# A change to a kernel

A Trainium2 kernel in raw Bass. Each change is traced through the code before it is run; then its result is given, and at the end why.

## The inputs

From the reference program:

~~~python
kernel_name = 'mk_flamingo_gated_d4_seqx_r8_a27d3c'
~~~

The reference program's inputs, by name, type and shape:

~~~text
x: float32 [32, 128, 128]
ctx_1024: float32 [32, 128, 128]
mask_BxSxS2_ff0: float32 [32, 128, 128]
mask_BxS2_ik0: int32 [32, 128]
g_xattn: float32 [4]
g_ffn: float32 [4]
L0_xattn_wq: float32 [128, 128]
L0_xattn_bq: float32 [128]
L0_xattn_wk: float32 [128, 128]
L0_xattn_bk: float32 [128]
L0_xattn_wv: float32 [128, 128]
L0_xattn_bv: float32 [128]
L0_xattn_wo: float32 [128, 128]
L0_xattn_bo: float32 [128]
L0_ffn_w1: float32 [512, 128]
L0_ffn_w2: float32 [128, 512]
L1_ffn_w_gate: float32 [512, 128]
L1_ffn_w_up: float32 [512, 128]
L1_ffn_w_down: float32 [128, 512]
L2_xattn_w_q: float32 [128, 128]
L2_xattn_w_kv: float32 [128, 16]
L2_xattn_w_concat: float32 [128, 128]
L2_ffn_switch_w: float32 [128, 8]
L2_ffn_switch_b: float32 [8]
L2_ffn_w1: float32 [8, 128, 512]
L2_ffn_b1: float32 [8, 512]
L2_ffn_w2: float32 [8, 512, 128]
L2_ffn_b2: float32 [8, 128]
L3_xattn_WQ: float32 [128, 128]
L3_xattn_WK: float32 [128, 128]
L3_xattn_WV: float32 [128, 128]
L3_xattn_WO: float32 [128, 128]
L3_ffn_W_exp: float32 [128, 512]
L3_ffn_b_exp: float32 [512]
L3_ffn_up_weights: float32 [9, 256, 2, 2]
L3_ffn_up_bias: float32 [512]
L3_ffn_down_weights: float32 [9, 256, 2, 2]
L3_ffn_W_con: float32 [512, 128]
L3_ffn_b_con: float32 [128]
L3_ffn_down_bias: float32 [128]
~~~

## The kernel

This version passes the check below. Parts that the changes do not touch are left out, as marked.

~~~python
from contextlib import ExitStack
import concourse.bass as bass
from concourse import mybir
ALU = mybir.AluOpType
ACT = mybir.ActivationFunctionType
AX = mybir.AxisListType
F32 = mybir.dt.float32
BF16 = mybir.dt.bfloat16
F16 = mybir.dt.float16
I32 = mybir.dt.int32
P = 128
NT = 32
# ... lines 13 to 17 left out
NQ = NT // QT
NP = NT // 2
HID = 512
NC = HID // P
NE = 8
# ... lines 23 to 29 left out
PART_ROWS = (NE + 1) * REGION
# ... lines 31 to 47 left out
LAST_PHASE = "F3"
ORDER = ["L0", "F0", "L1", "F1", "L2", "F2", "L3", "F3"]
def gated_layers(nc, A, out, q_scratch, v_scratch, o_scratch, slot_in, slot_out):
    phases = ORDER[:ORDER.index(LAST_PHASE) + 1]
    ctx = ExitStack()
    with ctx:
# ... lines 54 to 103 left out
        switch_w = sb("switch_w", [P, NE])
        switch_b = sb("switch_b", [P, NE])
# ... lines 106 to 126 left out
        con_nat = early[:, 0:HID].rearrange("p (n d) -> p n d", d=P)
        moe_w2 = sb("moe_w2", [P, NE, NC, P])
        con_bias = sb("con_bias", [P, 2, P])
# ... lines 130 to 132 left out
        up_row = sb("up_row", [1, HID])
        w_down = sb("w_down", [P, NC, P])
        quant_src = [bf_up[:, i // 2, i % 2, :] for i in range(4)] + [w_down[:, :, :].rearrange("p c d -> p (c d)")]
# ... lines 136 to 200 left out
        gate = sb("gate", [P, NT])
# ... lines 202 to 219 left out
        def shared_name(name):
            phase, _, signal = name.partition("_")
            if phase in ("a", "L1", "F3") and signal in ("xn", "xt", "xe"):
                return "tile_" + signal, {"a": 0, "L1": NQ, "F3": NQ + NT}[phase]
# ... lines 224 to 229 left out
            if name in ("a_qp", "F3_hp"):
                return "tile_proj", (phase == "F3") * 2 * NQ
            if phase in ("F0", "F1"):
                return "bit_" + signal, (phase == "F1" and signal != "hm") * NT
            return name, 0
        def S(name):
            name = shared_name(name)[0]
            if name not in s:
                s[name] = sem(name)
            return s[name]
# ... lines 240 to 246 left out
        def live(u, n=NT):
            return not isinstance(u, int) or 0 <= u < n
        def each_tile(eng, body, lead=1, tail=1, n=NT, loop_from=LOOP_FROM):
            for t in range(-lead, loop_from):
                body(t, t % 2)
            loop_to = n - max(2, 2 * ((lead + 1) // 2))
            with eng.Fori(loop_from, loop_to - 1, 2) as i:
                body(i, 0)
                body(i + 1, 1)
            for t in range(loop_to, n + tail):
                body(t, t % 2)
        def tile_of(buf, t):
            return buf[:, bass.ds(t * P, P)]
        def column(buf, t):
# ... lines 261 to 267 stand in the diff
        NORMS = {"F0": 0, "L1": NT, "F1": 2 * NT, "L2": 3 * NT, "L3": 4 * NT, "F3": 5 * NT}
        SIZES_FROM, SCALES_IN, QUANTISED_FROM = 9, 15, 17
        CON_AT, DOWN_FROM = 9, 12
        TENSOR_BETWEEN = {12: range(-X_LEAD, -5), 13: (-5,), 14: (-4, -3)}
        SCALAR_BETWEEN = {11: range(-X_LEAD, -6), 12: (-6, -5), 13: (-4, -3)}
        R_XT, R_HOT, R_RANK, R_ROW = 7, 10, 11, 12
        ROUTE_BEFORE = {-2: NT + 2, 5: NT + 3, 6: NT + 4, 7: NT + 5, 8: NT + 6, 9: NT + 7, 11: NT + 8}
        SECOND_TABLE_FROM, TRANSPOSED_AT, MASKS_FROM = 12, 13, 16
        RETURN_FROM = 30
        LAST_HEAD = {NS - 10: range(-X_LEAD, -6), NS - 6: (-6,), NS - 5: (-5,), NS - 4: (-4,), NS - 3: (-3,)}
        def first_of(quad_no):
            return quad_no % (NQ // PARTS) == 0
        def slots_before(part, i):
            return (part * NS_PART - i + OUT_RING - 1) // OUT_RING
# ... lines 282 to 285 left out
        def iterations(layer):
            return range(-1 - PROJECT if layer == "L0" else -X_LEAD, NT + (R_ROW - QT + 1 if layer == "L2" else ATT[layer]["lag"]))
        def quad_done(t, after):
            return (t - after) // QT if (t - after) % QT == 0 and 0 <= (t - after) // QT < NQ else None
# ... lines 290 to 294 left out
        def xt_bank(layer, u):
            return bank[5 if layer == "F0" and u < 3 else 6]
        def rows_in(slot):
            way, n = slot % WAYS, slot // WAYS
            return (f"q_out_slot_in{way}" if way < 2 else f"st_v_slot_in{way - 2}"), 16 * (NQ // 2 + n)
        def weights_in(slot):
            way, n = slot % WAYS, slot // WAYS
            return ((f"L0_oo_slot_w{way}", 16 * (NT // 2 + n)) if way < 2 else
                    (f"L0_v_slot_w{way - 2}", 16 * (NQ // 2 + n)))
        def rows_out(slot):
            return f"G_back{slot % OUT_RING}", 16 * (slot // OUT_RING)
        def bit_pairs(layer):
            return NP if layer == "F1" else 0
# ... lines 308 to 312 left out
        def _(sp):
            tok = "b s d -> s b d"
            def layer0_weight(i, name):
                sp.dma_start(l0_nat[:, i, :], A[name]).then_inc(S("w_l0"), 16)
            def chunk_load(c):
                first, last = CHUNKS[c]
                b, columns = slice(QT * first, QT * last), slice(QT * first * P, QT * last * P)
                sp.dma_start(x[:, columns].rearrange("p (b d) -> p b d", d=P),
                             A["x"][b].rearrange(tok)).then_inc(S(f"chunk_in{c}"), 16)
                if c == 0:
                    layer0_weight(2, "L0_xattn_wv")
                    layer0_weight(1, "L0_xattn_wk")
                    layer0_weight(3, "L0_xattn_wo")
                sp.dma_start(context[:, columns].rearrange("p (b d) -> p b d", d=P),
                             A["ctx_1024"][b].rearrange(tok)).then_inc(S(f"ctx_in_o_back{c}"), 16)
            layer0_weight(0, "L0_xattn_wq")
            for c in range(4):
# ... lines 330 to 345 stand in the diff
                                 A["L2_xattn_w_kv"][:, i * DH:(i + 1) * DH].unsqueeze(1).broadcast_to([P, NH, DH])
                                 ).then_inc(S("w_att"), 16)
                sp.dma_start(l2_wo[:, :], A["L2_xattn_w_concat"]).then_inc(S("w_att"), 16)
                sp.dma_start(l3_wq[:, :], A["L3_xattn_WQ"]).then_inc(S("w_att"), 16)
# ... lines 350 to 362 stand in the diff
                    u = t - 2
                    if live(u):
                        wait(sp, "t_on", u + 1)
                        sp.dma_start(o_scratch[u].rearrange("h i d -> i h d"),
                                     o_tok[:, u % 2, :].rearrange("i (h d) -> i h d", d=DH)
                                     ).then_inc(S(f"L0_oo_slot_w{u % 2}"), 16)
                    u = t - 3
                    if live(u):
                        wait(sp, f"L0_oo_slot_w{u % 2}", 16 * (u // 2 + 1))
                        past(sp, "t_ot", u - 3)
                        sp.dma_start(o_back[:, u % 4, :], o_scratch[u].rearrange("h (r c) d -> (h r) (c d)", r=8)
                                     ).then_inc(S(f"ctx_in_o_back{u % 4}"), 16)
                    c = quad(t, 8)
# ... lines 376 to 379 left out
                    if c is not None:
                        past(sp, "t_xt", c - 1)
                        sp.wait_ge(S(f"q_out_slot_in{c % 2}"), 16 * (c // 2 + 1))
# ... lines 383 to 386 left out
                    if c is not None:
                        past(sp, "t_pv", 2 * (QT * c - QT))
                        sp.wait_ge(S(f"st_v_slot_in{c % 2}"), 16 * (c // 2 + 1))
                        sp.dma_start(vals[:, c % 2 * QT:c % 2 * QT + QT, :, 0:DH].rearrange("k j h d -> k (j h) d"),
                                     v_scratch[QT * c:QT * c + QT].rearrange("u h i d -> i (u h) d")
                                     ).then_inc(S(f"L0_v_slot_w{c % 2}"), 16)
                    c = t + PROJECT
                    if live(c, NQ):
                        rows = slice(QT * c, QT * c + QT)
                        for n, (scratch, stage, name) in enumerate(((q_scratch, stage_q, "q_out_slot_in"),
                                                                    (v_scratch, stage_v, "st_v_slot_in"))):
                            sp.wait_ge(S("a_qv"), 2 * c + n + 1)
                            past(sp, f"{name}{c % 2}", 16 * (c // 2))
# ... lines 400 to 408 stand in the diff
            sp.wait_ge(S("wq_ready"), 5)
            sp.dma_start(bf_up[:, 0, 0, :], A["L3_ffn_W_exp"]).then_inc(S("w_f3"), 16)
# ... lines 411 to 416 stand in the diff
                for first, last, of in ((0, NE, slice(0, NE)), (NE, NE + 1, slice(NE - 1, NE))):
                    table = expert_w[first:last]
                    sp.dma_start(table[:, :, 0:HID], A["L2_ffn_w1"][of]).then_inc(S("w_table"), 16)
                    sp.dma_start(table[:, :, HID + NC:HID + BW],
                                 A["L2_ffn_b2"][of].unsqueeze(1).broadcast_to([last - first, P, P])
                                 ).then_inc(S("w_table"), 16)
                    for e in range(first, last):
                        sp.dma_start(expert_w[e, :, HID:HID + NC],
                                     A["L2_ffn_b1"][min(e, NE - 1)].rearrange("(c p) -> p c", p=P),
                                     allow_slow_non_contiguous=True).then_inc(S("w_table"), 16)
                sp.wait_ge(S("zero_set"), 1)
                n = ROWS // P // NE
                for i in range(NE):
                    sp.dma_start(expert_rows[i * n * P:(i + 1) * n * P, :].rearrange("(r p) d -> p r d", p=P),
                                 over_blocks(zeros[:, :], n)).then_inc(S("zeroed"), 16)
            if "L2" in phases:
                sp.wait_ge(S("L1_pv"), NT)
            if "F2" in phases:
# ... lines 435 to 445 left out
                for s_no in range(NS):
# ... lines 447 to 457 left out
                    row = sp.value_load(row_int[0:1, s_no:s_no + 1], min_val=part * PART_ROWS,
                                        max_val=(part + 1) * PART_ROWS - P)
                    sp.dma_start(slot_x[:, s_no % RING, :], expert_rows[bass.ds(row, P), :]
# ... lines 461 to 464 left out
                    sp.dma_start(weight_ring[:, s_no % WEIGHT_RING, :],
                                 expert_w[bass.ds(row // REGION - part * (NE + 1), 1)].rearrange("e d f -> (e d) f")
                                 ).then_inc(S(name), 16)
                returned_rows(1)
            done = {"L0": "L0_res", "F0": "F0_res", "L1": "L1_res", "F1": "F1_res", "L2": "L2_res",
                    "F2": "B_res", "L3": "L3_res", "F3": "F3_res"}[LAST_PHASE]
            before = 0
            if LAST_PHASE in ("L0", "L2", "L3"):
                done, before = "t_res", NT * ATT[LAST_PHASE]["number"]
# ... lines 474 to 482 left out
        def _(pool):
# ... lines 484 to 548 left out
            pool.wait_ge(S("a_xn"), NQ)
# ... lines 550 to 552 left out
            def butterfly_weights(n):
                src = A["L3_ffn_down_weights"][STAGES - 1 - n] if n < STAGES else A["L3_ffn_up_weights"][n - STAGES]
                pool.dma_start(bf_w[:, n % 2, :],
                               src.rearrange("k i j -> (k i j)").unsqueeze(0).broadcast_to([P, 1024])
                               ).then_inc(S(f"bf_in{n % 2}"), 16)
            def butterfly_step(k):
# ... lines 559 to 575 left out
                if i < 4:
                    c = i if up else (0, 2, 1, 3)[i]
                    weight = wv[:, c].unsqueeze(1).broadcast_to([P, 2, HID // 2 // w_n, w_n]) if up else wv[:, c]
# ... lines 579 to 597 left out
                pool.tensor_copy(rows[:, :, 1, :], left).then_inc(S("t_na"), 1)
                pool.wait_ge(S("t_na"), done + 3)
                pool.tensor_tensor(rows[:, :, 2, :], left, rows[:, :, 1, :], ALU.subtract).then_inc(S("t_na"), 1)
            n_butterfly = 0
            def butterfly_steps(n, last_stage):
                nonlocal n_butterfly
                for _ in range(n):
                    if n_butterfly < 6 * last_stage:
                        butterfly_step(n_butterfly)
                        n_butterfly += 1
            def down_begins():
                for i in range(2):
                    pool.wait_ge(S(f"q_out_slot_in{i}"), 16 * NQ // 2)
# ... lines 611 to 617 stand in the diff
                butterfly_weights(STAGES)
                butterfly_weights(STAGES + 1)
            def beside_last_attention():
                for v in range(NT):
                    split_maxima(2 * NT, v)
                    if v == 7:
                        norms(6 * NT, 16, 24, keep_scale=True)
                    elif v == 12:
                        norms(6 * NT, 24, NT, keep_scale=True)
                    elif v == 18:
                        norms(7 * NT, 0, 8)
                    elif v > 10:
                        butterfly_steps(3, 2 * STAGES)
                norms(7 * NT, 8, 24)
                norms(7 * NT, 24, NT)
            def quantised_weight(i, operation):
                own, inverse = quant_src[i], quant_inv[:, i:i + 1]
                if i == 0:
                    pool.wait_ge(S("wscale"), 1)
                if operation == 0:
                    link(pool.tensor_scalar(own, own, inverse, MAGIC, ALU.mult, ALU.add))
                elif operation == 1:
                    link(pool.tensor_scalar(own, own, -MAGIC, 1.0, ALU.add, ALU.mult))
# ... lines 641 to 648 stand in the diff
                    pool.wait_ge(S("con_T"), 1)
                if v >= DOWN_FROM:
                    butterfly_steps(3, STAGES)
                if 0 <= v - QUANTISED_FROM < 15:
                    quantised_weight(*divmod(v - QUANTISED_FROM, 3))
            for first, last in ((0, 8), (8, 24), (24, NT)):
                norms(NT, first, last)
            def rounded_F1(stats_before):
                pairs, steps = bit_pairs("F1"), NP + 2
                for j in range(-4, NP):
                    u, v = j + 4, j + 2
                    inv = small[:, j % 2, 8:12]
                    if live(u, NP) or live(v, NP):
                        pool.wait_ge(S("bit_inv"), steps + j + 5)
                    if live(u, NP):
# ... lines 664 to 669 left out
                    if j >= 3 and j % 4 == 3 and j < NP - 1:
# ... lines 671 to 685 left out
            if "F2" in phases:
# ... lines 687 to 693 left out
                def rows_of_quad(c):
                    pool.wait_ge(S("R_cnt"), c + 1)
                    first = starts_0[:, c // (NQ // PARTS), :] if first_of(c) else starts[:, QT, :]
# ... lines 697 to 701 left out
                    if first_of(c + 1):
                        link(pool.tensor_copy(ends[:, c // (NQ // PARTS), :], starts[:, QT, :]))
# ... lines 704 to 716 left out
                for c in range(NQ):
                    norm_of_quad(c)
                    if 1 <= c < NQ - 1:
                        rows_of_quad(c - 1)
                        scatter(c - 1)
                for s_no in range(NS):
# ... lines 723 to 728 left out
                    if s_no == 3:
                        rows_of_quad(NQ - 2)
                    elif s_no == 5:
                        scatter(NQ - 2)
                    elif s_no == 7:
                        rows_of_quad(NQ - 1)
                    elif s_no == 9:
                        scatter(NQ - 1)
# ... lines 737 to 753 left out
        def _(act):
            def row(name):
                return A[name].unsqueeze(0).broadcast_to([P, A[name].shape[0]])
            act.dma_start(gates[:, 0:4], row("g_xattn")).then_inc(S("gates_in"), 16)
            act.dma_start(gates[:, 4:8], row("g_ffn")).then_inc(S("gates_in"), 16)
            act.dma_start(bq_row[:, :], row("L0_xattn_bq")).then_inc(S("bias_in"), 16)
            act.dma_start(bv_row[:, :], row("L0_xattn_bv")).then_inc(S("bias_in"), 16)
            act.dma_start(bo_row[:, :], row("L0_xattn_bo")).then_inc(S("bias_in"), 16)
            act.dma_start(bk_row[:, :], row("L0_xattn_bk")).then_inc(S("bias_in"), 16)
            act.wait_ge(S("gates_in"), 32)
            act.activation(tgate[:, :], gates[:, :], ACT.Tanh).then_inc(S("tgate"), 1)
            def project(c):
                n = c + 1
                if live(n, NQ):
# ... lines 768 to 774 left out
                if live(c, NQ):
# ... lines 776 to 778 left out
                    if c < NQ // 2:
                        act.activation(contextT[:, QT * P * c:QT * P * (c + 1)], bank[2 + c % 2], ACT.Copy
                                       ).then_inc(S("a_ctxT"), 1)
            def attention(layer):
                number, own, lag = ATT[layer]["number"], layer != "L0", ATT[layer]["lag"]
                tiles, quads = number * NT, number * NQ
                own_quads = quads - NQ
                if not own:
                    act.wait_ge(S("one_head"), 1)
                def quad_bank(c):
                    return bank[2] if layer == "L2" and c == 0 else bank[5]
# ... lines 790 to 808 left out
                def iteration(t):
# ... lines 810 to 840 left out
                    u, w = t - lag, t - R_XT
                    if layer == "L2" and live(w):
# ... lines 843 to 847 left out
                    if layer == "L2" and live(w):
# ... lines 849 to 878 left out
            def bit_ffn(layer, gated, steps, next_iteration=None):
                pairs = bit_pairs(layer)
                for j in steps:
                    u = j + 3
                    if live(u, NP):
                        for r in range(2):
                            act.wait_ge(S("bit_hp"), 2 * (pairs + u) + r + 1)
                            if gated:
                                past(act, "bit_hm", 2 * (u - 1) + r + 1)
                                g = act.activation(bit_gate[:, r, :], bank[2 * r], ACT.Silu,
                                                   scale=small[:, u % 2, 12 + r:13 + r])
                            else:
                                past(act, "bit_ht", pairs + u - 1)
                                g = act.activation(bit_hid[:, 2 * (u % 2) + r, :], bank[2 * (u % 2) + r], ACT.Gelu,
                                                   scale=small[:, u % 2, 12 + r:13 + r])
                            g.then_inc(S("bit_ge"), 1)
                    u = j + 5
                    if live(u, NP):
                        past(act, "bit_qx", pairs + u - 1)
                        act.wait_ge(S("norms"), NORMS[layer] + 2 * u + 2)
                        for n in (2 * u, 2 * u + 1):
                            m = act.activation(xn_quad[:, n % 4, :], tile_of(x, n), ACT.Identity,
                                               bias=shift[:, n:n + 1], scale=rstd[:, n:n + 1])
                        m.then_inc(S("bit_xn"), 1)
                    u = j + 4
                    if live(u, NP):
                        act.wait_ge(S("bit_xt"), pairs + u + 1)
                        past(act, "bit_hp", 2 * (pairs + u - 1))
                        act.activation(xqT_bf[:, u % 2, :], xt_bank(layer, u).bitcast(F16)[:, 0:2 * P], ACT.Copy,
                                       bias=-HALF_ZERO).then_inc(S("bit_xe"), 1)
                    v = j + 2
                    if live(v, NP):
                        act.wait_ge(S("bit_ht"), pairs + v + 1)
                        past(act, "bit_yp", pairs + v - 1)
                        act.activation(bit_hidT[:, v % 2, :], bank[4 + v % 2].bitcast(F16)[:, 0:2 * HID], ACT.Copy,
                                       bias=-HALF_ZERO).then_inc(S("bit_he"), 1)
                    if next_iteration is not None and j in SCALAR_BETWEEN:
                        if j == min(SCALAR_BETWEEN):
                            act.wait_ge(S("bit_qx"), 2 * NP)
                        for t in SCALAR_BETWEEN[j]:
                            next_iteration(t)
# ... lines 920 to 927 stand in the diff
                        wait(act, "L1_xt", t + 4)
                        wait(act, "L1_sp", t + 2)
                        act.activation(xnT[:, 1 - p, :], bank[1 - p][:, 0:P], ACT.Copy).then_inc(S("L1_xe"), 1)
                    if live(t + 1):
                        wait(act, "L1_nm", t + 2)
                        wait(act, "L1_tp", t)
                        wait(act, "L1_r", 2 * t)
                        act.activation(hid2[:, 1 - p, 0:P], hid[:, 1 - p, 0:P], ACT.Exp,
                                       bias=small[:, 1 - p, 0:1],
                                       accum_out=small[:, 1 - p, 1:2]).then_inc(S("L1_ex"), 1)
                    if live(t):
                        wait(act, "L1_tp", t + 1)
                        wait(act, "L1_pv", t - 1)
                        act.activation(oT[:, p, :], bank[4 + p][:, 0:P], ACT.Copy).then_inc(S("L1_te"), 1)
                each_tile(act, l1, lead=3)
            if "F1" in phases:
                iteration = attention("L2")
                bit_ffn("F1", True, range(-5, NP), iteration)
            if "L2" in phases:
                for t in range(-2, NT + 2):
                    iteration(t)
            if "F2" in phases:
                last_iteration = attention("L3")
                def routing_weights(part):
                    at = slice(part * NT_PART, (part + 1) * NT_PART)
                    act.wait_ge(S("R_hot"), (part + 1) * NQ // PARTS)
# ... lines 954 to 974 left out
            if "L3" in phases:
# ... lines 976 to 979 left out
            if "F3" in phases:
# ... lines 981 to 996 left out
        def _(pe):
# ... lines 998 to 1005 left out
            def project(c):
                n = c + 1
                if live(n, NQ):
# ... lines 1009 to 1017 left out
                if live(c, NQ):
# ... lines 1019 to 1027 left out
                        m = pe.matmul(bank[7][:, j * P:(j + 1) * P], tile_of(contextT, QT * c + j),
                                      l0_T[:, 2, :], start=True, stop=True)
                    m.then_inc(S("a_qp"), 1)
                if c == 0:
                    for j in range(QT):
                        m = pe.matmul(bank[6][:, j * P:(j + 1) * P], tile_of(contextT, j), l0_T[:, 1, :],
                                      start=True, stop=True)
                    m.then_inc(S("t_kp"), 1)
            def attention(layer):
                number, own = ATT[layer]["number"], layer != "L0"
                lag, masked = ATT[layer]["lag"], layer == "L3"
                tiles, quads = number * NT, number * NQ
                own_tiles, own_quads = tiles - NT, quads - NQ
# ... lines 1041 to 1047 stand in the diff
                    "L0": (None, l0_T[:, 1, :], None, l0_T[:, 3, :]),
                    "L2": (l2_wq[:, :], l2_wkv[:, 0, :], l2_wkv[:, 1, :], l2_wo[:, :]),
                    "L3": (l3_wq[:, :], l3_wkv[:, 0, :], l3_wkv[:, 1, :], l3_wo[:, :])}[layer]
                def group(buf, u, g):
                    at = slice(u % QT * P, u % QT * P + P)
                    rows = slice(HR * g, HR * g + HR)
                    return buf[rows, u // QT % 2, at] if len(buf.shape) == 3 else buf[rows, u // QT % 2, :, at]
                def pair_of_scores(u, g, v, f):
                    if live(u):
                        pe.wait_ge(S("t_q23"), 2 * (quads + u // QT + 1))
                        pe.wait_ge(S("t_q01"), 2 * (quads + u // QT + 1))
                        past(pe, "t_ex", 2 * (tiles + u) + g)
                    if live(v):
# ... lines 1061 to 1115 left out
                def iteration(t):
                    u, w = t - lag, t - R_XT
                    routed = layer == "L2" and live(w)
                    if layer == "L2" and t == -6:
                        pe.wait_ge(S("bit_ge"), 2 * 2 * NP)
                    if layer == "L2" and t == -3:
                        pe.wait_ge(S("bit_hm"), 2 * NP)
                    if layer == "L2" and t == 0:
# ... lines 1124 to 1128 left out
                    if not own and t == -2:
                        pe.wait_ge(S("a_qv"), 2 * NQ)
# ... lines 1131 to 1135 left out
                    if layer == "L2":
# ... lines 1137 to 1142 left out
                            pe.wait_ge(S(f"ctx_in_o_back{u % 4}"), 16 * (u // 4 + 2))
                        past(pe, "t_oe", tiles + u)
                        pe.transpose(bank[7][:, 0:P], o_tok[:, u % 2, :] if own else o_back[:, u % 4, :], ident[:, :]
                                     ).then_inc(S("t_ot"), 1)
                    if routed:
                        pe.wait_ge(S("R_xn"), w + 1)
                        past(pe, "t_oe", done(u))
                        pe.transpose(bank[7][:, 2 * P:3 * P], ring[:, w % ROUTE_RING, 0:P], ident[:, :]).then_inc(S("R_xt"), 1)
                    if live(t + 1):
                        pe.wait_ge(S("t_na"), 4 * (tiles + t + 2))
                        past(pe, "t_nm", tiles + t + 1)
                        past(pe, "t_on", done(t - 1))
                        past(pe, "t_res", done(u))
# ... lines 1156 to 1162 stand in the diff
                        m.then_inc(S("wT"), 1)
                    if not own and t == CON_AT + 1:
                        pe.wait_ge(S("con_T"), 1)
                    c = quad(t, 6)
                    if c is not None:
                        if own:
                            pe.wait_ge(S("t_xn"), own_tiles + QT * (c + 1))
                            past(pe, "t_ve", own_quads + c)
                        else:
                            pe.wait_ge(S(f"L0_q{c % 2}"), 16 * (c // 2 + 1))
                        past(pe, "t_kn", quads + c)
                        for j in range(QT):
                            m = pe.transpose(quad_bank(c)[:, j * P:(j + 1) * P],
# ... lines 1176 to 1197 left out
                        pe.wait_ge(S("t_oe"), tiles + u + 1)
# ... lines 1199 to 1210 left out
                    if routed:
                        pe.wait_ge(S("R_xe"), w + 1)
                        past(pe, "t_oe", done(u + 1))
                        pe.matmul(bank[7][:, P:P + NE], xnT[:, w % 2, :], switch_w[:, :], start=True, stop=True
                                  ).then_inc(S("R_lp"), 1)
                    c = quad_done(t, R_RANK)
                    if layer == "L2" and c is not None:
# ... lines 1218 to 1227 left out
                    if own and c is not None:
# ... lines 1229 to 1233 left out
                        if layer == "L2" and c == 0:
# ... lines 1235 to 1238 left out
            def quantised_weights(layer, gated):
                for i in (0, 1, 2):
                    if i == 1 and not gated:
                        continue
                    n = {("F0", 0): 1, ("F0", 2): 2, ("F1", 0): 3, ("F1", 1): 4, ("F1", 2): 5}[layer, i]
# ... lines 1244 to 1250 left out
            def bit_ffn(layer, gated, steps, next_iteration=None):
                pairs = bit_pairs(layer)
                for j in steps:
                    u = j + 3
                    if live(u, NP):
# ... lines 1256 to 1267 left out
                    if live(v, NP):
# ... lines 1269 to 1277 left out
                    if live(u, NP):
# ... lines 1279 to 1285 left out
                    if live(v, NP):
                        pe.wait_ge(S("bit_hq"), pairs + v + 1)
                        past(pe, "bit_he", pairs + v - 1)
                        for r in range(2):
                            for c in range(NC):
                                at = r * HID + c * P
                                m = pe.transpose(bank[4 + v % 2].bitcast(F16)[:, at:at + P],
                                                 low_halves(bit_hid[:, 2 * (v % 2) + r, c * P:(c + 1) * P]),
                                                 ident_half[:, :])
                        m.then_inc(S("bit_ht"), 1)
                    if next_iteration is not None and j in TENSOR_BETWEEN:
                        for t in TENSOR_BETWEEN[j]:
                            next_iteration(t)
# ... lines 1299 to 1309 stand in the diff
                        wait(pe, "L1_xn", t + 4)
                        wait(pe, "L1_xe", t + 2)
                        pe.transpose(bank[1 - p][:, 0:P], xn[:, 1 - p, :], ident[:, :]).then_inc(S("L1_xt"), 1)
                    if live(t + 2):
                        wait(pe, "L1_xe", t + 3)
                        wait(pe, "L1_sm", t + 1)
                        pe.matmul(bank[2 + p][:, 0:P], xnT[:, p, :], tile_of(contextT, t + 2), start=True,
                                  stop=True).then_inc(S("L1_sp"), 1)
                    if live(t):
                        wait(pe, "L1_ex", t + 1)
                        wait(pe, "L1_te", t - 1)
                        pe.transpose(bank[4 + p][:, 0:P], hid2[:, p, 0:P], ident[:, :]).then_inc(S("L1_tp"), 1)
                    if live(t - 1):
                        wait(pe, "L1_te", t)
                        wait(pe, "L1_res", t - 2)
                        pe.matmul(bank[7 - p][:, 0:P], oT[:, 1 - p, :], tile_of(context, t - 1), start=True,
                                  stop=True).then_inc(S("L1_pv"), 1)
                each_tile(pe, l1, lead=3)
            if "F1" in phases:
                pe.wait_ge(S("L1_res"), NT)
                quantised_weights("F1", True)
                iteration = attention("L2")
                bit_ffn("F1", True, range(-4, NP), iteration)
            if "L2" in phases:
                for t in range(-2, NT + 2):
                    iteration(t)
# ... lines 1336 to 1342 stand in the diff
                    if t == NS_PART:
                        pe.wait_ge(S("R_slots"), 2)
                    if 0 <= t < NS:
                        expert[t] = pe.value_load(expert_int[0:1, t:t + 1], min_val=0, max_val=NE - 1)
                def last_weights():
                    pe.wait_ge(S("mask_f"), 1)
                    pe.wait_ge(S("R_cnt"), NQ)
                    for i in range(1 + HG):
                        m = pe.transpose(bank[7][:, i * NT:(i + 1) * NT], mask_f[:, i * P:(i + 1) * P],
                                         ident[0:NT, 0:NT])
                    m.then_inc(S("wT"), 1)
                pe.wait_ge(S("w_exp"), 16)
                pe.wait_ge(S("R_slots"), 1)
# ... lines 1356 to 1395 left out
            if "L3" in phases:
                for t in range(-2, iterations("L3").stop):
                    last_iteration(t)
            if "F3" in phases:
# ... lines 1400 to 1406 left out
                pe.wait_ge(S("up_row"), 1)
                for c in range(NC):
                    m = pe.matmul(bank[1][:, c:c + 1], up_row[0:1, c * P:(c + 1) * P], ones[0:1, 0:1],
# ... lines 1410 to 1435 left out
        def _(dve):
# ... lines 1437 to 1479 left out
            def project(c):
# ... lines 1481 to 1483 left out
                if live(c, NQ):
                    if c >= NQ // 2:
# ... lines 1486 to 1499 left out
            def attention(layer):
                number, own = ATT[layer]["number"], layer != "L0"
                lag, gate = ATT[layer]["lag"], ATT[layer]["gate"]
                tiles, quads = number * NT, number * NQ
# ... lines 1504 to 1517 left out
                def iteration(t):
                    u, v, w = t - lag, t + 2, t - R_XT
# ... lines 1520 to 1534 left out
                    if live(t + 1):
                        dve.wait_ge(S("t_mt"), tiles + t + 2)
                        past(dve, "t_s2", 2 * (tiles + t))
                        dve.tensor_tensor(nmax_one[:, (t + 1) % 2, :, :], over_blocks(bank[6][:, 3 * P:4 * P].bitcast(BF16)[:, 0:P], HG),
                                          max_row[:, :].unsqueeze(2).broadcast_to([P, HG, P]), ALU.mult
# ... lines 1540 to 1568 left out
                    if live(t - 1):
# ... lines 1570 to 1574 left out
                        dve.tensor_tensor(o_tok[:, (t - 1) % 2, :].rearrange("q (h d) -> q h d", d=DH), sums[:, :, 0:DH],
                                          o_inv[:, :].unsqueeze(2).broadcast_to([P, NH, DH]), ALU.mult
# ... lines 1577 to 1580 left out
                    if live(u):
# ... lines 1582 to 1584 left out
                        dve.scalar_tensor_tensor(out=tile_of(x, u), in0=bank[6][:, 2 * P:3 * P],
                                                 scalar=tgate[:, gate:gate + 1], in1=tile_of(x, u),
                                                 op0=ALU.mult, op1=ALU.add).then_inc(S("t_res"), 1)
                    c = quad_done(t, R_RANK) if layer == "L2" else None
# ... lines 1589 to 1593 left out
                    if layer == "L2" and live(w):
                        dve.wait_ge(S("R_lp"), w + 1)
                        dve.tensor_tensor(logits[:, w // QT % 2, w % QT, :], bank[7][:, P:P + NE], switch_b[:, :], ALU.add
# ... lines 1597 to 1601 left out
                    if layer == "L2" and c is not None:
                        hot_experts(c)
                    if layer == "L2" and t == NT + 2:
                        mask_rows()
                    c = quad_done(t, R_ROW)
                    if layer == "L2" and c is not None:
# ... lines 1608 to 1613 left out
                    if not own and 0 <= i < 5:
                        dve.wait_ge(S("w_quant"), 16 * 5)
                        link(dve.tensor_reduce(quant_sum[:, i:i + 1], quant_src[i], AX.X, ALU.add,
# ... lines 1617 to 1620 left out
            def mask_rows():
# ... lines 1622 to 1624 left out
                dve.tensor_copy(mask_f[:, P:(1 + HG) * P].rearrange("t (b n j) -> t b n j", b=HG, j=HR),
                                mask_f[:, 0:P].rearrange("t (b j) -> t b j", j=HR).unsqueeze(2)
                                .broadcast_to([NT, HG, HG, HR])).then_inc(S("mask_f"), 1)
            def hot_experts(c):
                own, of_quad = logits[:, c % 2, :, :], off_max[:, QT * c:QT * c + QT, :]
                most = quad_m.unsqueeze(2).broadcast_to([P, QT, NE])
# ... lines 1631 to 1639 left out
            def quantised_weights(gated, gate):
# ... lines 1641 to 1645 left out
                for col, i in enumerate((first, first, down, down, other)):
                    if i == down:
                        link(dve.tensor_scalar(ffn_sw[:, col:col + 1], quant_scale[:, i:i + 1], tgate[:, gate:gate + 1],
# ... lines 1649 to 1651 left out
            def bit_ffn(layer, gated, steps):
                pairs = bit_pairs(layer)
                for j in steps:
                    u, v = j + 4, j + 2
                    a, b = live(u, NP), live(v, NP)
# ... lines 1657 to 1662 left out
                    if live(j, NP):
# ... lines 1664 to 1682 left out
                    if live(j, NP):
# ... lines 1684 to 1689 left out
                    if live(j, NP):
# ... lines 1691 to 1706 left out
                            m = dve.tensor_scalar(xq[:, n, :], xn_quad[:, n, :], inv[:, r:r + 1], TO_HALF, ALU.mult,
                                                  ALU.add)
                        m.then_inc(S("bit_qx"), 1)
                    if b:
                        for r in range(2):
                            n = 2 * (v % 2) + r
                            m = dve.tensor_scalar(bit_hid[:, n, :], bit_hid[:, n, :], inv[:, 2 + r:3 + r], TO_HALF,
                                                  ALU.mult, ALU.add)
                        m.then_inc(S("bit_hq"), 1)
            def first_steps(t):
                if "F0" in phases:
                    if t == NT:
                        quantised_weights(False, 4)
# ... lines 1720 to 1727 stand in the diff
            if "L1" in phases:
                def l1(t, p):
                    if live(t + 2):
                        wait(dve, "L1_sp", t + 3)
                        wait(dve, "L1_ex", t + 1)
                        dve.scalar_tensor_tensor(out=hid[:, p, 0:P], in0=bank[2 + p][:, 0:P], scalar=L1_SCALE,
                                                 in1=tile_of(add_mask, t + 2), op0=ALU.mult,
                                                 op1=ALU.add).then_inc(S("L1_sm"), 1)
                    if live(t):
                        wait(dve, "L1_ex", t + 1)
                        dve.reciprocal(small[:, p, 2:3], small[:, p, 1:2]).then_inc(S("L1_r"), 1)
                    if live(t + 2):
                        wait(dve, "L1_sm", t + 3)
# ... lines 1741 to 1757 left out
            if "F1" in phases:
                quantised_weights(True, 5)
                bit_ffn("F1", True, range(-4, NP))
            def slot_table(part, step):
                of_part = slice(part * NS_PART, (part + 1) * NS_PART)
                local = slot_no[0:1, 0:NS_PART]
                if step == 0:
                    dve.wait_ge(S("R_start"), (part + 1) * NQ // PARTS)
# ... lines 1766 to 1780 left out
                elif step == 2:
                    link(dve.tensor_tensor(slot_of, local.unsqueeze(2).broadcast_to([1, NS_PART, NE - 1]),
# ... lines 1783 to 1791 left out
            if "L2" in phases:
                iteration = attention("L2")
                for t in range(iterations("L2").start, NT + 2):
# ... lines 1795 to 1797 left out
            if "F2" in phases:
                def gates_of(part):
# ... lines 1800 to 1803 left out
                    link(dve.tensor_scalar(gate[:, at], route_m[:, 1, at], tgate[:, 6:7], None, ALU.mult))
                    dve.sem_inc(S("R_gate"), 1)
                def last_masks(step):
# ... lines 1807 to 1823 left out
                    else:
                        first, last = KEEP_FROM[step - 3:step - 1]
                        n = last - first
                        link(dve.tensor_tensor(keep_home[step - 3][:, 0:n], ident_blocks[:, :].unsqueeze(1).unsqueeze(1)
                                               .broadcast_to([P, n, HG, HR]),
                                               keep_all[:, 1:1 + HG, first:last].rearrange("p b t -> p t b").unsqueeze(3)
# ... lines 1830 to 1832 left out
                def add_returned(first, last):
                    part = first // NT_PART
                    for t in range(first, last):
# ... lines 1836 to 1838 left out
                        dve.scalar_tensor_tensor(out=x[:, t * P:(t + 1) * P], in0=returned[part][:, at:at + P],
                                                 scalar=gate[:, t:t + 1], in1=x[:, t * P:(t + 1) * P],
# ... lines 1841 to 1868 left out
            if "L3" in phases:
# ... lines 1870 to 1878 left out
            if "F3" in phases:
                dve.wait_ge(S("bf_step"), 12 * STAGES)
                link(dve.tensor_tensor(up_row[:, :], up_row[:, :], bf_up[0:1, STAGES % 2, 1, :], ALU.add))
                dve.sem_inc(S("up_row"), 1)
                link(dve.tensor_tensor(con_bias[:, 0, :], con_bias[:, 0, :], con_bias[:, 1, :], ALU.add))
                link(dve.tensor_scalar(con_bias[:, 0, :], con_bias[:, 0, :], tgate[:, 7:8], None, ALU.mult))
# ... lines 1885 to 1889 left out
                def f3(t, p):
# ... lines 1891 to 1895 left out
                    if live(t):
                        dve.tensor_tensor(tile_of(x, t), tile_of(x, t), con_bias[:, 0, :],
# ... lines 1898 to 1921 left out
~~~

## The check

Each version is built for the chip and then run in the instruction-level simulator with its race detector on. The run must end, and the outputs must be finite and agree with the reference within bounds. A version can fail by a data race, a semaphore race, a deadlock, NaN or inf, wrong values, a read of memory that it has not written, or a refusal by the build. The simulator fills memory that was never written with NaN and refuses most reads of bytes that still belong to an earlier tile. The race detector takes semaphore waits and drains, with what follows from them, as order. Queue order serves between TensorE's matmuls and transposes, except in the row-tile case below; on another engine it does not order a compute instruction's write after an earlier compute instruction's read, whatever the distance. It also counts as data races, when nothing orders them, two engines on one PSUM bank and 32-partition quadrant, reads included; two matmuls from different row tiles of one tiling mode into one bank and quadrant; and two Pool instructions in which different Q7 cores both read or both write the same 16 partitions, the cores being counted from each operand's start partition. A wait on an engine's compute instruction covers its earlier compute instructions. Most reads of SBUF or PSUM bytes last written under another tensor's name are refused, padding included.

## Change 1, to the kernel above

~~~diff
--- before.py
+++ after.py
@@ -261,7 +261,7 @@
             return buf[:, bass.ds(t, 1)]
         def over_blocks(ap, n):
             return ap.unsqueeze(1).broadcast_to([ap.shape[0], n, ap.shape[1]])
-        ATT = {"L0": dict(number=0, gate=0, lag=4), "L2": dict(number=1, gate=2, lag=2),
+        ATT = {"L0": dict(number=0, gate=0, lag=5), "L2": dict(number=1, gate=2, lag=2),
                "L3": dict(number=2, gate=3, lag=2)}
         SPLIT_BY_POOL = ("L0", "L3")
         X_LEAD = 10
@@ -330,16 +330,7 @@
                 chunk_load(c)
             def row(name):
                 return A[name].unsqueeze(0).broadcast_to([P, A[name].shape[0]])
-            def quantised_layers_weight(i):
-                name = ("L0_ffn_w1", "L0_ffn_w2", "L1_ffn_w_gate", "L1_ffn_w_up", "L1_ffn_w_down")[i]
-                if i in (1, 4):
-                    sp.dma_start(quant_src[i], A[name]).then_inc(S("w_quant"), 16)
-                else:
-                    sp.dma_start(quant_src[i].rearrange("p (c d) -> p c d", d=P),
-                                 A[name].rearrange("(c p) d -> p c d", p=P)).then_inc(S("w_quant"), 16)
             def later_weights():
-                for n in range(2):
-                    sp.wait_ge(S(f"q_out_slot_in{n}"), 16 * NQ // 2)
                 sp.dma_start(l2_wq[:, :], A["L2_xattn_w_q"]).then_inc(S("w_att"), 16)
                 for i in range(2):
                     sp.dma_start(l2_wkv[:, i, :].rearrange("p (h d) -> p h d", d=DH),
@@ -350,13 +341,11 @@
                 sp.dma_start(l3_wkv[:, 0, :], A["L3_xattn_WK"]).then_inc(S("w_att"), 16)
                 sp.dma_start(l3_wkv[:, 1, :], A["L3_xattn_WV"]).then_inc(S("w_att"), 16)
                 sp.dma_start(l3_wo[:, :], A["L3_xattn_WO"]).then_inc(S("w_att"), 16)
-                sp.dma_start(switch_w[:, :], A["L2_ffn_switch_w"]).then_inc(S("w_moe"), 16)
-                sp.dma_start(switch_b[:, :], row("L2_ffn_switch_b")).then_inc(S("w_moe"), 16)
-                sp.dma_start(con_bias[:, 0, :], row("L3_ffn_b_con")).then_inc(S("w_con"), 16)
-                sp.dma_start(con_bias[:, 1, :], row("L3_ffn_down_bias")).then_inc(S("w_con"), 16)
-                sp.dma_start(up_row[:, :], A["L3_ffn_up_bias"].unsqueeze(0)).then_inc(S("w_con"), 16)
-                sp.dma_start(con_nat[:, :, :], A["L3_ffn_W_con"].rearrange("(c p) d -> p c d", p=P)
-                             ).then_inc(S("w_con"), 16)
+                sp.dma_start(switch_w[:, :], A["L2_ffn_switch_w"]).then_inc(S("w_att"), 16)
+                sp.dma_start(switch_b[:, :], row("L2_ffn_switch_b")).then_inc(S("w_att"), 16)
+                sp.dma_start(con_bias[:, 0, :], row("L3_ffn_b_con")).then_inc(S("w_f3"), 16)
+                sp.dma_start(con_bias[:, 1, :], row("L3_ffn_down_bias")).then_inc(S("w_f3"), 16)
+                sp.dma_start(up_row[:, :], A["L3_ffn_up_bias"].unsqueeze(0)).then_inc(S("w_f3"), 16)
                 sp.dma_start(mask_nat[:, :], A["mask_BxS2_ik0"]).then_inc(S("keep_in"), 16)
             def l0_rows():
                 for t in iterations("L0"):
@@ -400,9 +389,8 @@
                             sp.dma_start(scratch[rows].rearrange("u h (r c) d -> (h r) u (c d)", r=8),
                                          stage[:, rows, :]).then_inc(S(f"{name}{c % 2}"), 16)
                     if t == 1:
-                        later_weights()
-                    if 3 <= t < 8:
-                        quantised_layers_weight(t - 3)
+                        sp.dma_start(con_nat[:, :, :], A["L3_ffn_W_con"].rearrange("(c p) d -> p c d", p=P)
+                                     ).then_inc(S("w_con"), 16)
             sp.wait_ge(S("pool_set"), SET_VALS)
             l0_rows()
             sp.wait_ge(S("t_s1"), 2 * NT)
@@ -411,6 +399,7 @@
             sp.dma_start(bf_up[:, 0, 1, :], row("L3_ffn_b_exp")).then_inc(S("w_f3"), 16)
             sp.dma_start(add_mask[:, :].rearrange("p (b d) -> p b d", d=P),
                          A["mask_BxSxS2_ff0"].rearrange(tok)).then_inc(S("mask_in"), 16)
+            later_weights()
             sp.dma_start(moe_w2[:, :, :, :].rearrange("p e c d -> p (e c) d"),
                          A["L2_ffn_w2"].rearrange("e (c p) d -> p (e c) d", p=P)).then_inc(S("w_exp"), 16)
             if "F2" in phases:
@@ -611,7 +600,7 @@
                 butterfly_weights(0)
                 butterfly_weights(1)
             def up_begins():
-                pool.wait_ge(S("w_f3"), 16 * 2)
+                pool.wait_ge(S("w_f3"), 16 * 5)
                 pool.wait_ge(S("R_slots"), PARTS)
                 for c in range(4):
                     pool.wait_ge(S(f"scattered_{c}"), 16 * QT * PARTS)
@@ -641,8 +630,17 @@
                 else:
                     pool.tensor_scalar(quant_bf0[:, i, :] if i < 2 else quant_bf[:, i - 2, :], own, 1.0, -1.0,
                                        ALU.min, ALU.max).then_inc(S("wq_ready"), 1)
+            def quantised_layers_weight(i):
+                name = ("L0_ffn_w1", "L0_ffn_w2", "L1_ffn_w_gate", "L1_ffn_w_up", "L1_ffn_w_down")[i]
+                if i in (1, 4):
+                    pool.dma_start(quant_src[i], A[name]).then_inc(S("w_quant"), 16)
+                else:
+                    pool.dma_start(quant_src[i].rearrange("p (c d) -> p c d", d=P),
+                                 A[name].rearrange("(c p) d -> p c d", p=P)).then_inc(S("w_quant"), 16)
             for v in range(NT):
                 split_maxima(0, v)
+                if 1 <= v < 6:
+                    quantised_layers_weight(v - 1)
                 if v == DOWN_FROM - 4:
                     down_begins()
                 if v == DOWN_FROM:
@@ -920,8 +918,8 @@
             iteration = attention("L0")
             for t in iterations("L0"):
                 iteration(t)
-                if "F0" in phases and t > NT - 1:
-                    bit_ffn("F0", False, range(t - NT - 5, t - NT - 4) if t < NT + 3 else range(-2, NP))
+                if "F0" in phases and t > NT:
+                    bit_ffn("F0", False, range(t - NT - 6, t - NT - 5) if t < NT + 4 else range(-2, NP))
             if "L1" in phases:
                 def l1(t, p):
                     if live(t + 3):
@@ -1041,7 +1039,7 @@
                 pe.wait_ge(S("pool_set"), SET_VALS)
                 pe.wait_ge(S("fut"), 5)
                 if own:
-                    pe.wait_ge(S("w_att"), 16 * 8)
+                    pe.wait_ge(S("w_att"), 16 * 10)
                 def quad_bank(c):
                     return bank[2] if layer == "L2" and c == 0 else bank[5]
                 wq, wk, wv, wo = {
@@ -1156,7 +1154,7 @@
                         pe.transpose(bank[6][:, 3 * P:4 * P].bitcast(BF16)[:, 0:P], nmax_parts[:, (t + 1) % 2, :],
                                      ident_bf[:, :]).then_inc(S("t_mt"), 1)
                     if not own and t == CON_AT:
-                        pe.wait_ge(S("w_con"), 64)
+                        pe.wait_ge(S("w_con"), 16)
                         pe.wait_ge(S("t_kn"), quads + (t + 4) // QT + 1)
                         for i in range(NC):
                             m = pe.transpose(bank[5][:, i * P:(i + 1) * P], con_nat[:, i, :], ident[:, :])
@@ -1299,11 +1297,11 @@
             iteration = attention("L0")
             for t in iterations("L0"):
                 iteration(t)
-                if "F0" in phases and t == NT:
+                if "F0" in phases and t == NT + 1:
                     pe.wait_ge(S("t_mx"), 2 * NT)
                     quantised_weights("F0", False)
-                if "F0" in phases and t > NT - 1:
-                    bit_ffn("F0", False, range(t - NT - 4, t - NT - 3) if t < NT + 3 else range(-1, NP))
+                if "F0" in phases and t > NT:
+                    bit_ffn("F0", False, range(t - NT - 5, t - NT - 4) if t < NT + 4 else range(-1, NP))
             if "L1" in phases:
                 def l1(t, p):
                     if live(t + 3):
@@ -1336,7 +1334,6 @@
             if "F2" in phases:
                 last_iteration = attention("L3")
                 pe.wait_ge(S("t_ve"), NQ)
-                pe.wait_ge(S("w_moe"), 16 * 2)
                 w2 = moe_w2[:, :, :, :].rearrange("f e c d -> f (e c d)")
                 expert = {}
                 def load_expert(t):
@@ -1720,8 +1717,8 @@
                     bit_ffn("F0", False, range(t - NT - 4, t - NT - 3))
             iteration = attention("L0")
             for t in iterations("L0"):
-                if t > NT:
-                    first_steps(t - 1)
+                if t > NT + 1:
+                    first_steps(t - 2)
                 iteration(t)
             if "F0" in phases:
                 bit_ffn("F0", False, range(-1, NP))
~~~

### Trace

1. Hunks in order.
 - `ATT["L0"]` lag goes 4 to 5: `u = t - lag` in PE, ACT and DVE, and the end of `iterations("L0")`.
 - SP `quantised_layers_weight` leaves SP; the two `q_out_slot_in{n}` waits go from `later_weights`.
 - `switch_w`, `switch_b` move from `w_moe` to `w_att`; `con_bias`, `up_row` move from `w_con` to `w_f3`; `con_nat` leaves the function.
 - At `t == 1` SP issues only `con_nat` on `w_con`.
 - `later_weights()` is called after `mask_in`, behind `wq_ready` 5.
 - Pool `up_begins` waits `w_f3` 80.
 - Pool issues the five quantised weights at v = 1..5.
 - ACT, PE and DVE shift the F0 lead-in by one iteration.
 - PE: `w_att` 160, `w_con` 16, the `w_moe` wait removed.

2. Lead-in on ACT, NT = 32, NP = 16. `iterations("L0")` now ends with t = 36. Old: t = 32, 33, 34 gave j = -5, -4, -3, and t = 35 gave `range(-2, NP)`. New: `range(t - NT - 6, t - NT - 5)` gives t = 33: -5, 34: -4, 35: -3, and t = 36 takes the rest. No j is lost or doubled.

3. PE lead-in. t = 33 runs `quantised_weights("F0", False)` and j = -4; t = 34: -3; t = 35: -2; t = 36: `range(-1, NP)`. The residual tile at t = 33 is u = 28, as it was at t = 32 with lag 4. So the same three attention tails (29, 30, 31) interleave with the same F0 steps.

4. DVE lead-in. `if t > NT + 1: first_steps(t - 2)` gives t = 34, 35, 36 arguments 32, 33, 34; argument 32 still runs `quantised_weights(False, 4)`, and j runs -4, -3, -2. The loop is followed by `range(-1, NP)`. It matches steps 2 and 3.

5. Do F0's transposes meet L0's bank 6? `xt_bank` gives bank 5 for u < 3, and PE's j = -4, -3, -2 are u = 0, 1, 2. j = -1 (u = 3, bank 6) comes after `iteration(36)`, which handles u = 31. The old order put it after `iteration(35)`, also u = 31, so the relation is unaltered. The waits inside the F0 transpose are left out.

6. Does lag 5 outrun the `o_back` ring of four? SP at t loads u = t-3 after `past(sp, "t_ot", u - 3)`, so slot u%4 is rewritten only after tile u-4 was transposed. PE transposes tile u at t = u+5 after `ctx_in_o_back{u % 4}` reaches `16 * (u // 4 + 2)`: one from the context chunk, then u//4+1 loads. For u = 0 that is 32; for u = 4, 48; for u = 31, 16·9 = 144, made of one plus eight. SP's u = 4 load (t = 7) needs tile 0's transpose at PE t = 5, which needs nothing from SP beyond t = 3. No cycle. Each increment to one semaphore follows the wait for the previous one.

7. Banks 6 and 7 in the body. PE `past(pe, "t_oe", tiles + u)` and `past(pe, "t_res", done(u))` are keyed by u, not by t, so a later u moves them along. Before writing the max transpose in bank 6, PE at t needs residuals below u; DVE did u-1 in its iteration t-1. The projections into bank 7 use c = t-side counts and end before tile outputs start at t = 5. The rest of the body that names u is left out.

8. `w_att` count: `l2_wq` 1, `l2_wkv` 2, `l2_wo` 1, `l3_wq` 1, `l3_wkv` 2, `l3_wo` 1, `switch_w` 1, `switch_b` 1: ten, so 160 is the full total. PE waits for it on entering `attention("L2")`, before the routed `switch_w` matmul. DVE's `switch_b` add waits `R_lp`, which follows that PE wait. `w_moe` has no printed waiter left; a hidden one cannot be excluded.

9. Does the later call to `later_weights` make a circle? SP stands at `wq_ready` 5 before it. That comes from Pool at v = 17 + 3i + 2, last v = 31, in the L0 loop. PE needs `w_att` only at F1's `attention("L2")`, after L1. `mask_nat`'s printed use is not visible; `mask_rows` runs at L2 t = 34, well past. No cycle shown.

10. `w_f3` count: `bf_up` two, `con_bias` two, `up_row` one: 80. `up_begins` waits for all. DVE in F3 first waits `bf_step` `12 * STAGES`, which Pool's up steps produce after `up_begins`, so `up_row` and both `con_bias` rows have landed. The order is transitive and closed. `w_con` has one DMA, and PE waits 16: exact.

11. `con_nat` lost the wait for all `q_out_slot_in` DMAs. It lies in `early[:, 0:HID]`, whose other owners are left out. The old wait needed four stores per slot by t = 1, so c = 7 had been issued and PROJECT is at least 6. If `early` overlays `stage_q`, columns 0:512 are rows 0..3, chunk c = 0. Before c = 2 is sent, `past(sp, f"{name}{c % 2}", 16 * (c // 2))` waits for c = 0's store, and c = 6 is out by t = 1. So that overlap is ordered on SP. If `early` overlays the raw L0 weights, `sp.wait_ge(S("a_qv"), 2 * c + n + 1)` for c = 7 shows the transposes that read them were finished. Either reading closes.

12. The quantised weights on Pool also lost the `q_out` waits. Targets are `bf_up` and `w_down`; `w_down` has its own `sb`, `bf_up`'s allocation is left out. `bf_up` needs 2048 columns; with `bf_w` (2048) and `con_nat` (512) it could not share a 4096-column stage together. `down_begins` at v = 8 keeps its own `q_out` wait for `bf_w`. A clash of `bf_up` with live staging is the open risk.

13. Timing and legality of those loads. Pool may issue plain DMAs (SWDGE, by the Trainium skill's DMA page), the operands keep their shape and dtype, and the last dimension is contiguous. DVE waits `w_quant` 80 at its step i = 0, near t = 9; Pool passes v = 5 with maxima of earlier tiles, so no engine waits backwards. All five increments are counted in full.

14. Weighing: the counts, shifts and parities agree. The riskiest new access is the `con_nat` DMA without its wait, closed by `past(sp, f"{name}{c % 2}", 16 * (c // 2))`; the unseen aliasing of `bf_up` leaves a possible data race. The forecast is a pass.

Verdict before the run: it passes the check (chance of passing: 70 in 100).

### Result

The version passed the check. It also gave the right result on a Trainium2 chip.

## Why change 1 passed

A near version failed with a data race:

~~~text
RaceCondition: Single-core race (core 0)
READ(switch_w) without proper synchronization with prior op WRITE(switch_w) that updates w_moe to 16, but this READ only waited on w_moe >= 0. The prior op is SDMA packets on HWDGE queue of SP (qSPDynamicHW) engines 0,1,2,3,4,5,6,7,8,9,10,11,12,13,14,15 (#120 on engine 0).
Prior Instruction I-323 :  SP DMACopy out=[dt.float32@switch_w_set:[[8, 128], [1, 8]]] in=[dt.float32@in_L2_ffn_switch_w_dram_set:[[8, 128], [1, 8]]] queue=qSPDynamicHW mode=Copy oob_is_err=True cce_op=AluOpType.bypass single_packet=False ant_dge_precooked=True  update:S[w_moe]+=16
[cut]
~~~

From that version to this one:

~~~diff
--- before.py
+++ after.py
@@ -342,6 +342,6 @@
                 sp.dma_start(l3_wkv[:, 1, :], A["L3_xattn_WV"]).then_inc(S("w_att"), 16)
                 sp.dma_start(l3_wo[:, :], A["L3_xattn_WO"]).then_inc(S("w_att"), 16)
-                sp.dma_start(switch_w[:, :], A["L2_ffn_switch_w"]).then_inc(S("w_moe"), 16)
-                sp.dma_start(switch_b[:, :], row("L2_ffn_switch_b")).then_inc(S("w_moe"), 16)
+                sp.dma_start(switch_w[:, :], A["L2_ffn_switch_w"]).then_inc(S("w_att"), 16)
+                sp.dma_start(switch_b[:, :], row("L2_ffn_switch_b")).then_inc(S("w_att"), 16)
                 sp.dma_start(con_bias[:, 0, :], row("L3_ffn_b_con")).then_inc(S("w_f3"), 16)
                 sp.dma_start(con_bias[:, 1, :], row("L3_ffn_down_bias")).then_inc(S("w_f3"), 16)
@@ -1040,5 +1040,5 @@
                 pe.wait_ge(S("fut"), 5)
                 if own:
-                    pe.wait_ge(S("w_att"), 16 * 8)
+                    pe.wait_ge(S("w_att"), 16 * 10)
                 def quad_bank(c):
                     return bank[2] if layer == "L2" and c == 0 else bank[5]
@@ -1335,5 +1335,4 @@
                 last_iteration = attention("L3")
                 pe.wait_ge(S("t_ve"), NQ)
-                pe.wait_ge(S("w_moe"), 16 * 2)
                 w2 = moe_w2[:, :, :, :].rearrange("f e c d -> f (e c d)")
                 expert = {}
~~~

The weak place is `switch_w`. It is read in L2 by PE's routed matmul, and `switch_b` by DVE, while the change issues `later_weights()` after the L0 rows, following `wq_ready` 5 and the `mask_in` load.

In the near version both loads incremented `w_moe`. Its printed wait, `pe.wait_ge(S("w_moe"), 16 * 2)`, stood in F2, after the L2 loop in which PE runs the routed matmul for tiles 0 to 26 (`w = t - R_XT`, t up to 33). The `w_att` wait of `16 * 8` covered only the eight attention DMAs issued earlier. The message names `switch_w`, written by I-323, and a read that "only waited on w_moe >= 0". It does not print the reader; the routed matmul is likely.

This version puts both loads on `w_att`, ten DMAs in all. `pe.wait_ge(S("w_att"), 16 * 10)` at entry to L2's attention therefore covers `switch_w`. DVE's `switch_b` add waits `R_lp`, which follows that PE wait, so the F2 wait can go.

The kernel before the change also has its only printed `w_moe` wait in F2. There `w_con` 64 likely protected the read: `con_nat` was issued after `switch_w` on the SP queue. The DMA skill page says a semaphore increment lands after every earlier write from its SDMA engine, and the message shows `switch_w` on all 16. Here `con_nat` is issued first, so that cover is gone; the `w_quant` loads, which also followed `switch_w` on SP, are now issued by Pool.

The deciding rule is in the code and the message: the read needs a wait that covers its own load, directly or through a later load that is ordered behind it.

The trace in hindsight. The forecast was right. Step 8 decided it: 1+2+1+1+2+1+1+1 = 10 DMAs and a wait of 160, ahead of the `switch_w` matmul, with `switch_b` ordered through `R_lp`. It did not ask what had ordered these loads before the move. Step 10's five `w_f3` loads and 80 also recount correctly.

Steps 7, 9, 11, 12 and 13 rest partly on left-out lines: the bank 7 projections, the use of `mask_nat`, the owners of `early`, the place of `bf_up` with an assumed 4096-column stage, and DVE's turn "near t = 9". The pass settles that the detector found no clash there; the layout behind it stays unprinted.

To carry over. When a weight load moves later in a DMA queue, check that its own semaphore is waited in full before the first read. A wait on a later load of the same queue may have been covering it, and the move removes that cover.
